# A change to a kernel

A Trainium2 kernel in raw Bass. Each change is traced through the code before it is run; then its result is given, and at the end why.

## The inputs

From the reference program:

~~~python
kernel_name = 'mk_xattn_ffn_d2_seqx_r8_d155b2'
~~~

The reference program's inputs, by name, type and shape:

~~~text
x: float32 [4, 512, 128]
ctx_768: float32 [4, 154, 96]
L0_xattn_Wq: float32 [128, 128]
L0_xattn_bq: float32 [128]
L0_xattn_Wk: float32 [96, 128]
L0_xattn_bk: float32 [128]
L0_xattn_Wv: float32 [96, 128]
L0_xattn_bv: float32 [128]
L0_xattn_Wo: float32 [128, 128]
L0_xattn_bo: float32 [128]
L0_ffn_wg: float32 [128, 8]
L0_ffn_W: float32 [8, 128, 128]
L0_ffn_b: float32 [8, 128]
L1_xattn_Wq: float32 [128, 512]
L1_xattn_Wk: float32 [96, 512]
L1_xattn_Wv: float32 [96, 512]
L1_xattn_Wo: float32 [512, 128]
L1_xattn_bo: float32 [128]
L1_ffn_gate_w: float32 [16, 128]
L1_ffn_bias_e: float32 [16]
L1_ffn_up_w: float32 [16, 64, 128]
L1_ffn_down_w: float32 [16, 128, 64]
L1_ffn_shared_up: float32 [256, 128]
L1_ffn_shared_down: float32 [128, 256]
~~~

## The kernel

This version passes the check below. Parts that the changes do not touch are left out, as marked.

~~~python
from contextlib import ExitStack
import concourse.bass as bass
from concourse import mybir
ALU = mybir.AluOpType
ACT = mybir.ActivationFunctionType
AX = mybir.AxisListType.X
F32 = mybir.dt.float32
BF16 = mybir.dt.bfloat16
U32 = mybir.dt.uint32
P = 128
B = 4
NQ = 512
QT = NQ // P
NK = 154
DC = 96
D = 128
H0, HD0 = 16, 8
GH = 4
CH = 5
ROWS = GH * NK
PAIRS0 = H0 // 2
SCALE0 = HD0 ** -0.5
TERMS = [(0, 0), (0, 1), (0, 2), (1, 0), (1, 1), (2, 0)]
KR = len(TERMS) * 2 * HD0
KM = KR + 2
ODD = 52
PW = 3 * P
# ... lines 28 to 31 left out
FIRST = [128 * j // NK for j in range(CH)]
WIDE = [min(128 * j + 127, ROWS - 1) // NK - FIRST[j] + 1 for j in range(CH)]
E0 = 8
CAP = B * NQ // E0
E1 = 16
NG = 4
HT = 10
RT = 8
UPS = [[0, 1, 2], [3, 4, 5], [6, 7], [8, 9]]
PAD = -1.0e30
HIT = 1.0e30
EPS = 1e-5
def build(nc, x, ctx, wk0, bk0, wv0, bv0, wq0, bq0, wo0, bo0, wg, we, be,
          wq1, wk1, wv1, wo1, bo1, gate_w, bias_e, up_w, down_w, sup_w, sdown_w,
          cf, cb, kones, out):
    qd = nc.dram_tensor("q_parts", [3, P, B, NQ], BF16, kind="Internal").ap()
    kd = nc.dram_tensor("k_parts", [3, P, B, NK], BF16, kind="Internal").ap()
    es = ExitStack()
    with es:
        def sb(name, shape, dt=F32):
            return es.enter_context(nc.sbuf_tensor(name, shape, dt))
# ... lines 53 to 59 left out
        before = cbs[:, P:2 * P]
# ... lines 61 to 99 left out
        v0 = sb("v0", [P, B, CH, 4, GH, HD0 + 1])
        k1 = sb("k1", [P, B, PAIRS1, 2, NK])
        v1 = sb("v1", [P, B, CH, G1, 2, HD1 + 1])
        mx = sb("mx", [P, QT, H0])
        negm = sb("negm", [H0, NQ], BF16)
        rec0 = sb("rec0", [P, QT, GH])
        hh = keys[:, 0:HT * NQ].rearrange("p (t n) -> p t n", n=NQ)
        mxr = big[:, 0:4 * NQ].rearrange("p (t n) -> p t n", n=NQ)
        rr = big[:, 4 * NQ:9 * NQ].rearrange("p (t n) -> p t n", n=NQ)
        gg = big[:, 9 * NQ:13 * NQ].rearrange("p (t n) -> p t n", n=NQ)
        q1T = big[:, 13 * NQ:14 * NQ].rearrange("p (r n) -> p r n", n=P)
        mx1 = sb("mx1", [P, PAIRS1, 2])
        work = sb("work", [P, 4 * G1 * CH * P])
        s1 = work[:, 0:2 * G1 * CH * P].rearrange("p (t c) -> p t c", t=2)
        pt1 = work[:, 2 * G1 * CH * P:].rearrange("p (t c) -> p t c", t=2)
        rec1 = sb("rec1", [P, G1, GH])
        ao1 = big[:, 14 * NQ:15 * NQ]
        aoT1 = big[:, 15 * NQ:16 * NQ].rearrange("p (c n) -> p c n", n=P)
        qr = work[:, 9 * NQ:10 * NQ]
        nat = work[:, 0:8 * NQ].rearrange("p (t n) -> p t n", n=NQ)
        nat_we = nat[:, 0:2, :].rearrange("p t (e h) -> p (t e) h", h=P)
        nat_up = nat[:, 2:4, :].rearrange("p t (e h) -> p (t e) h", h=P)
        nat_dn = nat[:, 4:6, :].rearrange("p t (e h) -> p (t e) h", h=P)
        nat_sup = nat[:, 6, 0:256].rearrange("p (t h) -> p t h", h=P)
        nat_sdn = nat[:, 6, 256:512].rearrange("p (t h) -> p t h", h=P)
        nat_gw = nat[0:E1, 7, 0:P]
        lsh = sb("lsh", [P, QT, E1])
        lex = sb("lex", [P, QT, E1])
        tick = sb("tick", [P, 2])
        col = sb("col", [P, QT])
        col2 = sb("col2", [P, QT])
        gate = sb("gate", [P, B, QT])
        top = sb("top", [P, QT, 8])
        pin = sb("pin", [P, QT, 16])
        eout = sb("eout", [P, QT, 20])
        pout, gout = eout[:, :, 0:16], eout[:, :, 0:12]
        mk = sb("mk", [P, QT, E0], BF16)
        loc = sb("loc", [P, QT, E0])
        carry = sb("carry", [P, B + 1, E0])
        part = sb("part", [P, QT, P], BF16)
        km = part[:, :, 0:E0]
        c3 = part[:, :, 0:3 * E1].rearrange("p t (s e) -> p t s e", s=3)
        cT = sb("cT", [P, B, NQ], BF16)
        kTf = sb("kTf", [E0, NQ])
        sco = sb("sco", [P, QT, E1])
        scb = sb("scb", [P, QT, E1])
        two = sb("two", [P, QT * NG, 6])
        gin = sb("gin", [P, QT, 12])
        gm = sb("gm", [P, QT, NG])
        ein = sb("ein", [P, QT, 20])
        cw = sb("cw", [P, QT, E1])
        ps = [es.enter_context(nc.psum_tensor(f"ps{n}", [P, 512], F32)) for n in range(8)]
        s = {n: es.enter_context(nc.semaphore(n)) for n in (
            "ld_ctx ld_x ld_cf ld_cb ld_b ld_w0 ld_w1 ld_nat ld_kones zeros padded ones_row kst_free "
            "ctxT_ps ctxT_in pads k0_ps k0_f k0_hi k0_r k0_mid k0_r2 k0_lo k_wr k_st c_pad k1_ps k1_lo k1_hi "
            "ctx4_in v_ps0 v_ps1 v0_in v1_in v_ones wt_ps wt_in "
            "q0_ps q0_f q0_hi q0_r q0_mid q0_r2 q0_lo q_wr q_st "
            "a_mp a_mx a_mT a_negm a_nm_st a_s a_exp a_pv a_rec a_nrm a_at a_ate a_op "
            "b_lg b_c b_sh b_ex b_mask b_pre b_loc b_keep b_kT b_kTb b_kTf b_bc b_mx b_mm b_bias "
            "c_q1 c_q1e c_qk c_mx c_sub c_tr c_exp c_pv c_rec c_nrm c_at c_ate c_op "
            "d_lg d_ex d_c d_c3 d_cTp d_cT d_up d_cb d_r d_g d_h d_dn out_wr "
            "xb0 xb2 r0 r1 r2 r3").split()}
        for k in range(4):
            for n in ("ln_st", "ln_ag", "ln_ve", "ln_rs", "ln_xn", "ln_xT", "ln_T"):
                s[f"{n}{k}"] = es.enter_context(nc.semaphore(f"{n}{k}"))
        s["ln_Tf1"] = es.enter_context(nc.semaphore("ln_Tf1"))
        s["ln_Tf3"] = es.enter_context(nc.semaphore("ln_Tf3"))
        def full(b, per, n, ring):
            return b * per + max(n + 1 - ring, 0)
        def phases(eng, first, step_a, step_b, step_c, step_d):
            with eng.Fori(0, B) as b:
                first(b)
            for step in (step_a, step_b, step_c, step_d):
                for i in range(QT):
                    step(0, None, i)
                with eng.Fori(1, B) as b:
                    for i in range(QT):
                        step(b, b - 1, i)
                for i in range(QT):
                    step(None, B - 1, i)
        RESID = {1: ("r0", 1), 2: ("r1", QT), 3: ("r2", QT)}
        block = es.enter_context(nc.Block())
        @block.sync
        def _(sp):
            sp.dma_start(ctxa, ctx.rearrange("b k c -> k b c")[0:P]).then_inc(s["ld_ctx"], 16)
            sp.dma_start(ctxb, ctx.rearrange("b k c -> k b c")[P:NK]).then_inc(s["ld_ctx"], 16)
            sp.dma_start(cfs[:], cf).then_inc(s["ld_cf"], 16)
            sp.dma_start(xs[:], x.rearrange("b (t p) d -> p (b t) d", p=P)).then_inc(s["ld_x"], 16)
            for dst, src in ((bo0s, bo0), (bo1s, bo1), (biases, bias_e)):
                sp.dma_start(dst[:], src.partition_broadcast(P)).then_inc(s["ld_b"], 16)
            sp.dma_start(wq1s[:], wq1).then_inc(s["ld_w1"], 16)
            sp.dma_start(wk1s, wk1).then_inc(s["ld_w1"], 16)
            sp.dma_start(wv1s, wv1).then_inc(s["ld_w1"], 16)
            sp.dma_start(wo1s[:], wo1.rearrange("(c p) n -> p c n", p=P)).then_inc(s["ld_w1"], 16)
            for n, have in enumerate(("k0_hi", "k0_mid", "k0_lo")):
                sp.wait_ge(s[have], 1)
                sp.dma_start(kd[n], kp[:, n, :].rearrange("p (b k) -> p b k", b=B)).then_inc(s["k_wr"], 16)
            sp.wait_ge(s["zeros"], 1)
            sp.wait_ge(s["k_wr"], 48)
            for t, (_, part) in enumerate(TERMS):
                for a in range(2):
                    for odd in range(2):
                        at = (t * 2 + a) * HD0
                        o = odd * ODD + a * NK
                        src = kd[part].rearrange("(r o a d) b k -> o a d b r k", o=2, a=2, d=HD0)[odd, a]
                        for b in range(B):
                            sp.dma_start(kst[at:at + HD0, b, odd:PAIRS0:2, o:o + NK],
                                         src[:, b]).then_inc(s["k_st"], 16)
            sp.dma_start(kst[KR:KM].rearrange("p b (r o) c -> p (b r) (o c)", o=2),
                         kones.unsqueeze(1).broadcast_to([2, B * PAIRS0 // 2, 2 * PW])).then_inc(s["ld_kones"], 16)
            def first(b):
                for n, have in enumerate(("q0_hi", "q0_mid", "q0_lo")):
                    sp.wait_ge(s[have], b + 1)
                    sp.dma_start(qd[n][:, b, :], qp[:, n, :]).then_inc(s["q_wr"], 16)
                sp.wait_ge(s["q_wr"], 48 * b + 48)
                for t, (part, _) in enumerate(TERMS):
                    sp.dma_start(qst[16 * t:16 * t + 16, b, :, :],
                                 qd[part].rearrange("(r q) b n -> q b r n", q=16)[:, b]).then_inc(s["q_st"], 16)
            def step_a(new, old, i):
                if new is not None and i == QT - 1:
                    sp.wait_ge(s["a_negm"], new + 1)
                    for a in range(2):
                        sp.dma_start(qst[KR + a:KR + a + 1, new, :, :],
                                     negm[a:H0:2, :]).then_inc(s["a_nm_st"], 16)
            def nothing(new, old, i):
                pass
            def step_d(new, old, i):
                if old is not None and i == QT - 1:
                    sp.wait_ge(s["r3"], old + 1)
                    sp.dma_start(out.rearrange("(b t p) d -> b p t d", b=B, p=P)[old],
                                 xs[:].rearrange("p (b t) d -> p b t d", b=B)[:, old]).then_inc(s["out_wr"], 16)
            phases(sp, first, step_a, nothing, nothing, step_d)
            sp.wait_ge(s["out_wr"], 16 * B)
        @block.gpsimd
        def _(pool):
            nc.gpsimd.memset(keys[0:KM, :].bitcast(U32), 0).then_inc(s["zeros"], 1)
            nc.gpsimd.memset(k1[:], 0.0).then_inc(s["padded"], 1)
            pool.wait_ge(s["ld_cf"], 16)
            def ln(k, b):
                pool.wait_ge(s[f"ln_ve{k}"], b + 1)
                nc.gpsimd.tensor_tensor(rstd[:, b, :], ve[:, b, :], minus_half, ALU.pow).then_inc(s[f"ln_rs{k}"], 1)
            def add_bias(k, b, bias, done):
                pool.wait_ge(s[f"ln_xn{k}"], QT * b + QT)
                xb = xs[:].rearrange("p (b t) d -> p b t d", b=B)[:, b]
                nc.gpsimd.tensor_tensor(xb, xb, bias[:].unsqueeze(1).broadcast_to([P, QT, D]), ALU.add)\
                    .then_inc(s[done], 1)
            pool.wait_ge(s["ld_b"], 48)
            def first(b):
                ln(0, b)
                pool.wait_ge(s["q0_hi"], b + 1)
                nc.gpsimd.tensor_tensor(qr, qf, qp[:, 0, :], ALU.subtract).then_inc(s["q0_r"], 1)
                pool.wait_ge(s["q0_mid"], b + 1)
                pool.wait_ge(s["q_wr"], 48 * b)
                nc.gpsimd.tensor_tensor(qp[:, 2, :], qr, qp[:, 1, :], ALU.subtract).then_inc(s["q0_lo"], 1)
                add_bias(0, b, bo0s, "xb0")
            def step_a(new, old, i):
                pass
            def step_b(new, old, i):
                if new is not None and i == 0:
                    ln(1, new)
            def step_c(new, old, i):
                if new is not None and i == 0:
                    ln(2, new)
                    add_bias(2, new, bo1s, "xb2")
            def step_d(new, old, i):
                if old is not None:
                    for j in ([0] if i == 0 else []) + ([i + 1] if i + 1 < QT else []):
                        for t in UPS[j]:
                            pool.wait_ge(s["d_r"], HT * old + t + 1)
                            pool.wait_ge(s["d_dn"], HT * old)
                            if t < RT:
                                pool.wait_ge(s["d_g"], RT * old + t + 1)
                            nc.gpsimd.tensor_tensor(hh[:, t, :], gg[:, t % 4, :] if t < RT else rr[:, t % 5, :],
                                                    rr[:, t % 5, :], ALU.mult).then_inc(s["d_h"], 1)
                if new is not None and i == 0:
                    ln(3, new)
            phases(pool, first, step_a, step_b, step_c, step_d)
        @block.scalar
        def _(act):
# ... lines 279 to 313 left out
            def lnT_out(k, b):
                act.wait_ge(s[f"ln_xT{k}"], b + 1)
                if k == 0:
                    act.wait_ge(s["q0_ps"], b)
                    nc.scalar.activation(lnTf[:], ps[0][:], ACT.Copy).then_inc(s["ln_T0"], 1)
                    return
                nc.scalar.activation(lnT[:, b, :], ps[0][:], ACT.Copy).then_inc(s[f"ln_T{k}"], 1)
                if k != 2:
                    act.wait_ge(s["b_lg" if k == 1 else "d_lg"], b)
                    nc.scalar.activation(lnTf[:], ps[0][:], ACT.Copy).then_inc(s[f"ln_Tf{k}"], 1)
            def first(b):
                lnT_out(0, b)
                act.wait_ge(s["q0_f"], b + 1)
                act.wait_ge(s["q_wr"], 48 * b)
                nc.scalar.activation(qp[:, 0, :], qf, ACT.Copy).then_inc(s["q0_hi"], 1)
                act.wait_ge(s["q0_r"], b + 1)
                nc.scalar.activation(qp[:, 1, :], qr, ACT.Copy).then_inc(s["q0_mid"], 1)
                act.wait_ge(s["v_ps1"], b + 1)
                for j in range(CH):
                    bank, at = ((6, 0), (6, 256), (7, 0), (7, 256), (6, 128))[j]
                    v = ps[bank][:, at:at + G1 * WIDE[j] * HD1].rearrange("p (g w d) -> p g w d", g=G1, w=WIDE[j])
                    for w in range(WIDE[j]):
                        nc.scalar.activation(v1[:, b, j, :, w, 0:HD1], v[:, :, w, :], ACT.Copy,
                                             scale=winmask[:, j, w:w + 1]).then_inc(s["v1_in"], 1)
            def step_a(new, old, i):
                if old is not None:
# ... lines 340 to 344 left out
                    if i == QT - 1:
                        act.wait_ge(s["a_at"], old + 1)
                        nc.scalar.activation(aoT0[:], ps[1][:], ACT.Copy).then_inc(s["a_ate"], 1)
                if new is not None and i == QT - 1:
                    act.wait_ge(s["a_mT"], new + 1)
                    act.wait_ge(s["a_nm_st"], 32 * new)
# ... lines 351 to 365 left out
            def step_c(new, old, i):
                def q1_out(b, i):
                    act.wait_ge(s["c_q1"], QT * b + i + 1)
                    act.wait_ge(s["c_qk"], 16 * b + 4 * i)
                    nc.scalar.activation(q1T.rearrange("p r n -> p (r n)"), ps[0][:], ACT.Copy).then_inc(s["c_q1e"], 1)
                def exps(b, i):
                    for u in range(3):
                        n = 3 * i + u
                        c = 512 if u < 2 else 256
                        act.wait_ge(s["c_tr"], 12 * b + n + 1)
                        act.wait_ge(s["c_pv"], full(b, 2 * QT, 2 * i + 1, 4))
                        nc.scalar.activation(pt1[:, i % 2, 512 * u:512 * u + c], ps[4 + n % 2][:, 0:c], ACT.Exp,
                                             scale=SCALE1).then_inc(s["c_exp"], 1)
                if old is not None:
# ... lines 380 to 387 left out
                    if i < QT - 2:
                        q1_out(old, i + 2)
                if new is not None and i == 0:
                    lnT_out(2, new)
            def step_d(new, old, i):
# ... lines 393 to 398 left out
                if new is not None:
# ... lines 400 to 405 left out
                    if i == 3:
                        act.wait_ge(s["d_cTp"], new + 1)
                        nc.scalar.activation(cT[:, new, :], ps[0][:, 0:256].bitcast(BF16), ACT.Copy)\
                            .then_inc(s["d_cT"], 1)
            phases(act, first, step_a, step_b, step_c, step_d)
        @block.tensor
        def _(pe):
# ... lines 413 to 435 left out
                   ctxT[0:DC, h * 2 * NK:(h + 1) * 2 * NK], start=True, stop=True).then_inc(s["k1_ps"], 1)
            pe.wait_ge(s["ld_nat"], 128)
            blocks_of = ([[nat_we[:, 4 * n + e, :] for e in range(4)] for n in range(2)]
                   + [[nat_up[:, 4 * n + e, :] for e in range(4)] for n in range(2)]
                   + [[nat_sup[:, e, :] for e in range(2)]]
                   + [[nat_dn[:, 4 * n + e, :] for e in range(4)] for n in range(2)]
                   + [[nat_sdn[:, e, :] for e in range(2)]])
            for n, blocks in enumerate(blocks_of):
                if n >= 2:
                    pe.wait_ge(s["wt_in"], n - 1)
                for e, w in enumerate(blocks):
                    last = nc.tensor.transpose(ps[2 + n % 2][:, e * P:(e + 1) * P], w, ident)
                last.then_inc(s["wt_ps"], 1)
            pe.wait_ge(s["wt_in"], 7)
            nc.tensor.transpose(ps[2][:, 0:E1], nat_gw, ident[0:E1, 0:E1]).then_inc(s["wt_ps"], 1)
            pe.wait_ge(s["k1_lo"], 8)
            pe.wait_ge(s["k1_hi"], 8)
            pe.wait_ge(s["ld_cb"], 16)
            def ln(k, b):
                for i in range(QT):
                    pe.wait_ge(s[f"ln_xn{k}"], QT * b + i + 1)
                    last = nc.tensor.transpose(ps[0][:, i * P:(i + 1) * P], xn[:, i, :], ident)
                last.then_inc(s[f"ln_xT{k}"], 1)
            def first(b):
                pe.wait_ge(s["ln_T0"], b)
                ln(0, b)
                pe.wait_ge(s["ln_T0"], b + 1)
                pe.wait_ge(s["q0_f"], b)
                mm(ps[1][:], wq0s[:], lnTf[:], start=True, stop=True).then_inc(s["q0_ps"], 1)
                pe.wait_ge(s["ctx4_in"], b + 1)
                pe.wait_ge(s["v0_in"], CH * b)
                for j in range(CH):
                    last = mm(ps[4 + j // 4][:, j % 4 * P:j % 4 * P + P], ctx4[:, j * P:(j + 1) * P], wv0s,
                              start=True, stop=True)
                last.then_inc(s["v_ps0"], 1)
                pe.wait_ge(s["v1_in"], 8 * b)
                for j in (0, 4, 1, 2, 3):
                    bank, at = ((6, 0), (6, 256), (7, 0), (7, 256), (6, 128))[j]
                    n = WIDE[j] * HD1
                    rhs = wv1s.rearrange("p (g c) -> p g c", g=G1)[:, :, FIRST[j] * HD1:FIRST[j] * HD1 + n]
                    last = mm(ps[bank][:, at:at + G1 * n].rearrange("p (g c) -> p g c", g=G1),
                              ctx4[0:DC, j * P:(j + 1) * P], rhs, start=True, stop=True)
                last.then_inc(s["v_ps1"], 1)
            PARTS = [[(0, 0)], [(0, P)], [(0, 2 * P), (1, 0)], [(1, P)], [(1, 2 * P)]]
            def step_a(new, old, i):
                def maxima(p):
                    n = PAIRS0 * i + p
                    o = p % 2 * ODD
                    pe.wait_ge(s["a_mx"], full(new, PAIRS0 * QT, n, 2))
                    mm(ps[2 + p % 2][:, 0:2 * NK], qst[0:KR, new, p, i * P:(i + 1) * P],
                       kst[0:KR, new, p, o:o + 2 * NK], start=True, stop=True).then_inc(s["a_mp"], 1)
                def scores(j):
                    n = CH * i + j
                    pe.wait_ge(s["a_exp"], full(old, CH * 4, n, 2))
                    for q, (e, c) in enumerate(PARTS[j]):
                        last = mm(ps[4 + n % 2][:], kst[:, old, 2 * i + e, c:c + P], qst[:, old, 2 * i + e, :],
                                  start=(q == 0), stop=(q == len(PARTS[j]) - 1))
                    last.then_inc(s["a_s"], 1)
                def values(j):
                    n = CH * i + j
                    pe.wait_ge(s["a_exp"], CH * 4 * old + n + 1)
                    if j == 0:
                        pe.wait_ge(s["a_nrm"], full(old, 4, i, 2))
                    for q in range(QT):
                        last = mm(ps[6 + i % 2][:, 36 * q:36 * q + 36], pt0[:, n % 4, q * P:(q + 1) * P],
                                  v0[:, old, j, i].rearrange("p a d -> p (a d)"),
                                  start=(j == 0 and q == 0), stop=(j == CH - 1), skip_group_check=True)
                    last.then_inc(s["a_pv"], 1)
                if new is not None and i == 0:
                    pe.wait_ge(s["q_st"], 96 * new + 96)
                    if isinstance(new, int):
                        pe.wait_ge(s["k_st"], 16 * 24 * B)
                        pe.wait_ge(s["wt_in"], 9)
                        pe.wait_ge(s["ln_T0"], B)
                        pe.wait_ge(s["q0_f"], B)
                        pe.wait_ge(s["v0_in"], CH * B)
                        pe.wait_ge(s["v1_in"], 8 * B)
                if old is not None and i == 0:
                    pe.wait_ge(s["a_nm_st"], 32 * old + 32)
                    pe.wait_ge(s["ld_kones"], 16)
                    pe.wait_ge(s["v_ones"], B)
                order = [[0, 1], [2, 3], [4, 5], [6], [7]]
                if old is not None:
                    scores(0)
                    scores(1)
                for j in range(CH):
                    if new is not None:
                        for p in order[j]:
                            maxima(p)
                    if old is not None:
                        values(j)
                        if j + 2 < CH:
                            scores(j + 2)
                if i == QT - 1:
                    if old is not None:
                        pe.wait_ge(s["a_nrm"], 4 * old + 4)
                        pe.wait_ge(s["r0"], old)
                        for q in range(QT):
                            last = nc.tensor.transpose(ps[1][:, q * P:(q + 1) * P], ao0[:, q, :], ident)
                        last.then_inc(s["a_at"], 1)
                    if new is not None:
                        pe.wait_ge(s["a_mx"], PAIRS0 * QT * (new + 1))
                        pe.wait_ge(s["a_negm"], new)
                        for q in range(QT):
                            last = nc.tensor.transpose(ps[0][0:H0, q * P:(q + 1) * P], mx[:, q, :], ident)
                        last.then_inc(s["a_mT"], 1)
                    if old is not None:
                        pe.wait_ge(s["a_ate"], old + 1)
                        for q in range(QT):
                            last = mm(ps[1][:, q * P:(q + 1) * P], aoT0[:, q * P:(q + 1) * P], wo0s[:],
                                      start=True, stop=True)
                        last.then_inc(s["a_op"], 1)
            def step_b(new, old, i):
                def spread(e):
                    pe.wait_ge(s["b_mx"], full(old, E0, e, 2))
                    mm(ps[4 + e % 2][:], sel8[:, e, :], cT[:, old, :], start=True, stop=True).then_inc(s["b_bc"], 1)
                if old is not None:
                    if i == 0:
                        if isinstance(old, int):
                            pass
                        pe.wait_ge(s["b_kTb"], old + 1)
                        spread(0)
                        spread(1)
                        pe.wait_ge(s["b_kTf"], old + 1)
                        pe.wait_ge(s["r1"], QT * old)
                        for q in range(QT):
                            last = mm(ps[6][:, q * P:(q + 1) * P], kTf[:, q * P:(q + 1) * P], bes[:],
                                      start=(q == 0), stop=False, skip_group_check=True)
                        last.then_inc(s["b_bias"], 1)
                    if i < QT - 1:
                        spread(2 * i + 2)
                        spread(2 * i + 3)
                    for e in (2 * i, 2 * i + 1):
                        pe.wait_ge(s["b_mx"], E0 * old + e + 1)
                        for q in range(QT):
                            last = mm(ps[6][:, q * P:(q + 1) * P], mxr[:, e % 4, q * P:(q + 1) * P], weT[:, e, :],
                                      start=False, stop=(e == E0 - 1), skip_group_check=True)
                        last.then_inc(s["b_mm"], 1)
                if new is not None:
                    if i == 0:
                        if isinstance(new, int):
                            pe.wait_ge(s["r0"], B)
                            pe.wait_ge(s["a_negm"], B)
                        pe.wait_ge(s["b_kTf"], new)
                        ln(1, new)
                    if i == 1:
                        pe.wait_ge(s["ln_Tf1"], new + 1)
                        for q in range(QT):
                            last = mm(ps[0][:, q * E0:(q + 1) * E0], lnTf[:, q * P:(q + 1) * P], wgs[:],
                                      start=True, stop=True)
                        last.then_inc(s["b_lg"], 1)
                    if i == 2:
                        pe.wait_ge(s["b_mask"], new + 1)
                        mm(ps[0][:, 0:QT * E0], before, mk[:].rearrange("p t e -> p (t e)"),
                           start=True, stop=False, skip_group_check=True)
                        for q in range(QT):
                            last = mm(ps[0][:, (q + 1) * E0:(QT + 1) * E0].rearrange("p (t e) -> p t e", e=E0),
                                      onesb, mk[:, q:q + 1, :].broadcast_to([P, QT - q, E0]),
                                      start=False, stop=(q == QT - 1), skip_group_check=True)
                        last.then_inc(s["b_pre"], 1)
                    if i == 3:
                        pe.wait_ge(s["b_keep"], new + 1)
                        for q in range(QT):
                            last = nc.tensor.transpose(ps[0][:, 64 * q:64 * q + 64].bitcast(BF16), part[:, q, :], identb)
                        last.then_inc(s["b_kT"], 1)
            def step_c(new, old, i):
                def queries(b, i):
                    pe.wait_ge(s["ln_T2"], b + 1)
                    pe.wait_ge(s["c_q1e"], QT * b + i)
                    for p in range(PAIRS1):
                        last = mm(ps[0][:, p * P:(p + 1) * P], wq1s[:, p * P:(p + 1) * P],
                                  lnT[:, b, i * P:(i + 1) * P], start=True, stop=True)
                    last.then_inc(s["c_q1"], 1)
                def scores(b, i):
                    pe.wait_ge(s["c_q1e"], QT * b + i + 1)
                    for p in range(PAIRS1):
                        n = PAIRS1 * i + p
                        pe.wait_ge(s["c_sub"], full(b, 16, n, 2))
                        mm(ps[2 + p % 2][:, 0:2 * NK], q1T[:, p, :], k1[:, b, p].rearrange("p a k -> p (a k)"),
                           start=True, stop=True).then_inc(s["c_qk"], 1)
                def turn(b, i):
                    pe.wait_ge(s["c_sub"], 16 * b + 4 * i + 4)
                    for u in range(3):
                        n = 3 * i + u
                        pe.wait_ge(s["c_exp"], full(b, 12, n, 2))
                        for c in range(4 if u < 2 else 2):
                            last = nc.tensor.transpose(ps[4 + n % 2][:, c * P:(c + 1) * P],
                                                       s1[:, i % 2, (4 * u + c) * P:(4 * u + c + 1) * P], ident)
                        last.then_inc(s["c_tr"], 1)
                def values(b, i):
                    for g in range(G1):
                        pe.wait_ge(s["c_nrm"], full(b, 2 * QT, 2 * i + g, 2))
                        for j in range(CH):
                            c = CH * g + j
                            pe.wait_ge(s["c_exp"], 12 * b + 3 * i + c // 4 + 1)
                            f, w = FIRST[j], WIDE[j]
                            last = mm(ps[6 + g][:, f * 65:(f + w) * 65], pt1[:, i % 2, c * P:(c + 1) * P],
                                      v1[:, b, j, g, 0:w, :].rearrange("p w d -> p (w d)"),
                                      start=(j == 0), stop=(j == CH - 1), skip_group_check=True)
                        last.then_inc(s["c_pv"], 1)
                if old is not None:
                    if i == 0:
                        pe.wait_ge(s["c_pad"], 1)
                        queries(old, 0)
                        scores(old, 0)
                        turn(old, 0)
                        queries(old, 1)
                    if i < QT - 1:
                        scores(old, i + 1)
                    values(old, i)
                    if i < QT - 1:
                        turn(old, i + 1)
                    pe.wait_ge(s["c_nrm"], 2 * QT * old + 2 * i + 2)
                    pe.wait_ge(s["r2"], QT * old + i)
                    for c in range(4):
                        last = nc.tensor.transpose(ps[1][:, c * P:(c + 1) * P], ao1[:, c * P:(c + 1) * P], ident)
                    last.then_inc(s["c_at"], 1)
                    if i < QT - 2:
                        queries(old, i + 2)
                    pe.wait_ge(s["c_ate"], QT * old + i + 1)
                    for c in range(4):
                        last = mm(ps[1][:, 0:D], aoT1[:, c, :], wo1s[:, c, :], start=(c == 0), stop=(c == 3))
                    last.then_inc(s["c_op"], 1)
                if new is not None and i == 0:
                    if isinstance(new, int):
                        pe.wait_ge(s["r1"], QT * B)
                    else:
                        pe.wait_ge(s["c_q1e"], QT * old + 3)
                    ln(2, new)
                if new is not None and old is not None and i == 0:
                    pe.wait_ge(s["ln_T2"], new + 1)
            def step_d(new, old, i):
                def up(t):
                    pe.wait_ge(s["d_r"], full(old, HT, t, 2))
                    mm(ps[2 + t % 2][:], upT[:, t, :], lnT[:, old, :], start=True, stop=True).then_inc(s["d_up"], 1)
                    if t < RT:
                        pe.wait_ge(s["d_g"], full(old, RT, t, 2))
                        mm(ps[4 + t % 2][:], sel48[:, t, :], cT[:, old, :], start=True, stop=True).then_inc(s["d_cb"], 1)
                if old is not None:
                    if i == 0:
                        pe.wait_ge(s["d_cT"], old + 1)
                        for t in UPS[0]:
                            up(t)
                        pe.wait_ge(s["r3"], old)
                    if i < QT - 1:
                        for t in UPS[i + 1]:
                            up(t)
                    for t in UPS[i]:
                        pe.wait_ge(s["d_h"], HT * old + t + 1)
                        for q in range(QT):
                            last = mm(ps[6][:, q * P:(q + 1) * P], hh[:, t, q * P:(q + 1) * P], dnT[:, t, :],
                                      start=(t == 0 and q == 0), stop=(t == HT - 1), skip_group_check=True)
                        last.then_inc(s["d_dn"], 1)
                if new is not None:
                    if i == 0:
                        if isinstance(new, int):
                            pe.wait_ge(s["r2"], QT * B)
                        pe.wait_ge(s["d_cT"], new)
                        ln(3, new)
                    if i == 1:
                        pe.wait_ge(s["ln_Tf3"], new + 1)
                        for q in range(QT):
                            last = mm(ps[0][:, q * E1:(q + 1) * E1], lnTf[:, q * P:(q + 1) * P], gateT[:],
                                      start=True, stop=True)
                        last.then_inc(s["d_lg"], 1)
                    if i == 3:
                        pe.wait_ge(s["d_c3"], new + 1)
                        for q in range(QT):
                            last = nc.tensor.transpose(ps[0][:, 64 * q:64 * q + 64].bitcast(BF16), part[:, q, :], identb)
                        last.then_inc(s["d_cTp"], 1)
            phases(pe, first, step_a, step_b, step_c, step_d)
        @block.vector
        def _(dve):
            tt, ts, stt = nc.vector.tensor_tensor, nc.vector.tensor_scalar, nc.vector.scalar_tensor_tensor
            v = nc.vector
            class Chain:
                def __init__(self, name, base, per):
                    self.sem, self.base, self.per, self.n = s[name], base * per, per, 0
                def __call__(self, ins):
                    self.n += 1
                    ins.then_inc(self.sem, 1)
                    dve.wait_ge(self.sem, self.base + self.n)
                def add(self, ins):
                    self.n += 1
                    ins.then_inc(self.sem, 1)
                def wait(self):
                    dve.wait_ge(self.sem, self.base + self.n)
                def hold(self):
                    self.add(v.memset(tick[:, 1:2], 0.0))
            v.memset(ctxT[DC:DC + 1, :], 1.0).then_inc(s["ones_row"], 1)
            v.memset(ctx4[:, ROWS:CH * P], 0.0)
            v.memset(part[:], 0.0)
            v.memset(pin[:], PAD)
            v.memset(gin[:], PAD)
            v.memset(ein[:], PAD)
            v.memset(carry[:, 0, :], 0.0).then_inc(s["pads"], 1)
            for n in range(2):
                dve.wait_ge(s["k0_ps"], n + 1)
                v.tensor_copy(kf[:, n * 2 * NK:(n + 1) * 2 * NK], ps[4 + n][:, 0:2 * NK]).then_inc(s["k0_f"], 1)
            dve.wait_ge(s["k0_hi"], 1)
            tt(kr, kf, kp[:, 0, :], ALU.subtract).then_inc(s["k0_r"], 1)
            dve.wait_ge(s["k0_mid"], 1)
            tt(kp[:, 2, :], kr, kp[:, 1, :], ALU.subtract).then_inc(s["k0_lo"], 1)
            dve.wait_ge(s["padded"], 1)
            for n in range(2 * PAIRS1):
                p, h = n // 2, n % 2
                dve.wait_ge(s["k1_ps"], n + 1)
                v.tensor_copy(k1[64:P, 2 * h:2 * h + 2, p, 1, :],
                              ps[4 + n % 4][64:P, 0:2 * NK].rearrange("p (b k) -> p b k", b=2)).then_inc(s["k1_hi"], 1)
            dve.wait_ge(s["ld_cf"], 16)
            for b in range(B):
                v.tensor_copy(v0[:, b, :, :, :, HD0], headmask.unsqueeze(2).broadcast_to([P, CH, 4, GH]))
                v.tensor_copy(v1[:, b, :, :, :, HD1], winmask.unsqueeze(2).broadcast_to([P, CH, G1, 2]))\
                    .then_inc(s["v_ones"], 1)
            dve.wait_ge(s["ld_x"], 16)
            dve.wait_ge(s["ctxT_in"], 2)
            dve.wait_ge(s["ones_row"], 1)
            dve.wait_ge(s["ld_w0"], 112)
            dve.wait_ge(s["ld_b"], 48)
            dve.wait_ge(s["pads"], 1)
            def ln(k, b):
                xb = xs[:].rearrange("p (b t) d -> p b t d", b=B)[:, b]
                if k:
                    name, per = RESID[k]
                    dve.wait_ge(s[name], per * b + per)
                dve.wait_ge(s[f"ln_xn{k}"], QT * b)
                if k and isinstance(b, int):
                    dve.wait_ge(s[f"ln_xn{k - 1}"], QT * B)
                    dve.wait_ge(s[f"ln_xT{k - 1}"], B)
                for i in range(QT):
                    v.bn_stats(st[:, i, :], xb[:, i, :]).then_inc(s[f"ln_st{k}"], 1)
                dve.wait_ge(s[f"ln_st{k}"], QT * b + QT)
                v.memset(tick[:, 0:1], 0.0).then_inc(s[f"ln_ag{k}"], 1)
                for i in range(QT):
                    v.bn_aggr(mv[:, i, :], st[:, i, :]).then_inc(s[f"ln_ag{k}"], 1)
                dve.wait_ge(s[f"ln_ag{k}"], (QT + 1) * b + QT + 1)
                ts(ve[:, b, :], mv[:, :, 1], EPS, None, ALU.add).then_inc(s[f"ln_ve{k}"], 1)
                dve.wait_ge(s[f"ln_rs{k}"], b + 1)
                dve.wait_ge(s[f"ln_xT{k}"], b)
                for i in range(QT):
                    ts(xn[:, i, :], xb[:, i, :], mv[:, i, 0:1], rstd[:, b, i:i + 1], ALU.subtract, ALU.mult)\
                        .then_inc(s[f"ln_xn{k}"], 1)
            def first(b):
                ln(0, b)
                dve.wait_ge(s["v_ps1"], b)
                v.tensor_copy(ctx4[:, 0:ROWS].rearrange("p (a k) -> p a k", a=GH),
                              ctxT[:].rearrange("p (b k) -> p b k", b=B)[:, b].unsqueeze(1)
                              .broadcast_to([DC + 1, GH, NK])).then_inc(s["ctx4_in"], 1)
                dve.wait_ge(s["q0_ps"], b + 1)
                dve.wait_ge(s["q0_r"], b)
                dve.wait_ge(s["q0_hi"], b)
                ts(qf, ps[1][:], bq0s[:], None, ALU.add).then_inc(s["q0_f"], 1)
                dve.wait_ge(s["v_ps0"], b + 1)
                for j in range(CH):
                    src = ps[4 + j // 4][:, j % 4 * P:j % 4 * P + P]
                    tt(v0[:, b, j, :, :, 0:HD0], src.rearrange("p (g a d) -> p g a d", g=4, a=GH),
                       headmask[:, j, :].unsqueeze(1).unsqueeze(3).broadcast_to([P, 4, GH, HD0]), ALU.mult)\
                        .then_inc(s["v0_in"], 1)
            def step_a(new, old, i):
                if new is not None:
                    for p in range(PAIRS0):
                        dve.wait_ge(s["a_mp"], PAIRS0 * QT * new + PAIRS0 * i + p + 1)
                        if p == 0 and i == 0:
                            dve.wait_ge(s["a_mT"], new)
                        v.reduce_max(mx[:, i, 2 * p:2 * p + 2],
                                     ps[2 + p % 2][:, 0:2 * NK].rearrange("p (a k) -> p a k", a=2), AX)\
                            .then_inc(s["a_mx"], 1)
                if old is not None:
                    dve.wait_ge(s["a_pv"], 4 * CH * old + CH * i + CH)
                    o = ps[6 + i % 2][:, 0:QT * 36].rearrange("p (q a d) -> p q a d", q=QT, a=GH)
                    dve.wait_ge(s["a_nrm"], 4 * old + i)
                    v.reciprocal(rec0[:], o[:, :, :, HD0]).then_inc(s["a_rec"], 1)
                    dve.wait_ge(s["a_rec"], 4 * old + i + 1)
                    dve.wait_ge(s["a_at"], old)
                    tt(ao0[:].rearrange("p q (g a d) -> p q g a d", g=4, a=GH)[:, :, i], o[:, :, :, 0:HD0],
                       rec0[:].unsqueeze(3).broadcast_to([P, QT, GH, HD0]), ALU.mult).then_inc(s["a_nrm"], 1)
                    if i == QT - 1:
                        dve.wait_ge(s["a_op"], old + 1)
                        dve.wait_ge(s["xb0"], old + 1)
                        xb = xs[:].rearrange("p (b t) d -> p b (t d)", b=B)[:, old]
                        tt(xb, ps[1][:], xb, ALU.add).then_inc(s["r0"], 1)
            def step_b(new, old, i):
                if old is not None:
                    for j in ([0] if i == 0 else []) + ([i + 1] if i + 1 < QT else []):
                        for e in (2 * j, 2 * j + 1):
                            dve.wait_ge(s["b_bc"], E0 * old + e + 1)
                            dve.wait_ge(s["b_mm"], full(old, E0, e, 4))
                            tt(mxr[:, e % 4, :], ps[4 + e % 2][:], lnT[:, old, :], ALU.mult).then_inc(s["b_mx"], 1)
                    if i == QT - 1:
                        dve.wait_ge(s["b_mm"], E0 * old + E0)
                        xb = xs[:].rearrange("p (b t) d -> p b t d", b=B)[:, old]
                        for q in range(QT):
                            stt(xb[:, q, :], ps[6][:, q * P:(q + 1) * P], gate[:, old, q:q + 1], xb[:, q, :],
                                ALU.mult, ALU.add).then_inc(s["r1"], 1)
                if new is None:
                    return
                if i == 0:
# ... lines 833 to 864 left out
            def step_c(new, old, i):
                def shift(b, i):
                    for p in range(PAIRS1):
                        n = PAIRS1 * i + p
                        dve.wait_ge(s["c_qk"], 16 * b + n + 1)
                        raw = ps[2 + p % 2][:, 0:2 * NK].rearrange("p (a k) -> p a k", a=2)
                        dve.wait_ge(s["c_sub"], full(b, 16, n, 4))
                        v.reduce_max(mx1[:, p, :], raw, AX).then_inc(s["c_mx"], 1)
                        dve.wait_ge(s["c_mx"], 16 * b + n + 1)
                        dve.wait_ge(s["c_tr"], full(b, 12, 3 * i + 2, 6))
                        at = p // 2 * CH * P + p % 2 * 2 * NK
                        tt(s1[:, i % 2, at:at + 2 * NK].rearrange("p (a k) -> p a k", a=2), raw,
                           mx1[:, p, :].unsqueeze(2).broadcast_to([P, 2, NK]), ALU.subtract).then_inc(s["c_sub"], 1)
                if i == 0 and old is None:
                    v.memset(s1.rearrange("p t (g c) -> p t g c", g=G1)[:, :, :, ROWS:CH * P], 0.0)\
                        .then_inc(s["c_pad"], 1)
                if old is not None:
# ... lines 882 to 897 left out
                    tt(xb, ps[1][:, 0:D], xb, ALU.add).then_inc(s["r2"], 1)
                if new is not None and i == 0:
                    ln(2, new)
            def step_d(new, old, i):
# ... lines 902 to 917 left out
                if i == 1:
# ... lines 919 to 960 left out
                    assert c.n == c.per
            phases(dve, first, step_a, step_b, step_c, step_d)
def _consts():
    import numpy as np
    import ml_dtypes
    cf = np.zeros((P, P + 34), np.float32)
# ... lines 967 to 989 left out
_INS = ["x", "ctx_768", "L0_xattn_Wk", "L0_xattn_bk", "L0_xattn_Wv", "L0_xattn_bv", "L0_xattn_Wq", "L0_xattn_bq",
# ... lines 991 to 993 left out
def kernel(**inputs):
    import numpy as _np
    import concourse.bacc as _bacc
    from concourse import mybir as _mybir
    from concourse.bass_utils import run_bass_kernel_spmd as _run
    nc = _bacc.Bacc("TRN2", target_bir_lowering=False, num_devices=1)
    arrays, args = {}, []
    for name in _INS:
        a = _np.ascontiguousarray(inputs[name])
        arrays[f"in_{name}"] = a
        args.append(nc.dram_tensor(f"in_{name}", a.shape, _mybir.dt.from_np(a.dtype), kind="ExternalInput").ap())
    for name, a in zip(("const_f", "const_b", "const_k"), _consts()):
        arrays[name] = a
        args.append(nc.dram_tensor(name, a.shape, _mybir.dt.from_np(a.dtype), kind="ExternalInput").ap())
    args.append(nc.dram_tensor("out", (B * NQ, D), F32, kind="ExternalOutput").ap())
# ... lines 1009 to 1012 left out
~~~

## The check

Each version is built for the chip and then run in the instruction-level simulator with its race detector on. The run must end, and the outputs must be finite and agree with the reference within bounds. A version can fail by a data race, a semaphore race, a deadlock, NaN or inf, wrong values, a read of memory that it has not written, or a refusal by the build. The simulator fills memory that was never written with NaN and refuses most reads of bytes that still belong to an earlier tile.

## Change 1, to the kernel above

~~~diff
--- before.py
+++ after.py
@@ -167,12 +167,15 @@
         def full(b, per, n, ring):
             return b * per + max(n + 1 - ring, 0)
         def phases(eng, first, step_a, step_b, step_c, step_d):
-            with eng.Fori(0, B) as b:
+            first(0)
+            with eng.Fori(1, B) as b:
                 first(b)
             for step in (step_a, step_b, step_c, step_d):
                 for i in range(QT):
                     step(0, None, i)
-                with eng.Fori(1, B) as b:
+                for i in range(QT):
+                    step(1, 0, i)
+                with eng.Fori(2, B) as b:
                     for i in range(QT):
                         step(b, b - 1, i)
                 for i in range(QT):
@@ -503,7 +506,7 @@
                     last.then_inc(s["a_pv"], 1)
                 if new is not None and i == 0:
                     pe.wait_ge(s["q_st"], 96 * new + 96)
-                    if isinstance(new, int):
+                    if old is None:
                         pe.wait_ge(s["k_st"], 16 * 24 * B)
                         pe.wait_ge(s["wt_in"], 9)
                         pe.wait_ge(s["ln_T0"], B)
@@ -573,7 +576,7 @@
                         last.then_inc(s["b_mm"], 1)
                 if new is not None:
                     if i == 0:
-                        if isinstance(new, int):
+                        if old is None:
                             pe.wait_ge(s["r0"], B)
                             pe.wait_ge(s["a_negm"], B)
                         pe.wait_ge(s["b_kTf"], new)
@@ -657,7 +660,7 @@
                         last = mm(ps[1][:, 0:D], aoT1[:, c, :], wo1s[:, c, :], start=(c == 0), stop=(c == 3))
                     last.then_inc(s["c_op"], 1)
                 if new is not None and i == 0:
-                    if isinstance(new, int):
+                    if old is None:
                         pe.wait_ge(s["r1"], QT * B)
                     else:
                         pe.wait_ge(s["c_q1e"], QT * old + 3)
@@ -688,7 +691,7 @@
                         last.then_inc(s["d_dn"], 1)
                 if new is not None:
                     if i == 0:
-                        if isinstance(new, int):
+                        if old is None:
                             pe.wait_ge(s["r2"], QT * B)
                         pe.wait_ge(s["d_cT"], new)
                         ln(3, new)
@@ -759,7 +762,7 @@
                     name, per = RESID[k]
                     dve.wait_ge(s[name], per * b + per)
                 dve.wait_ge(s[f"ln_xn{k}"], QT * b)
-                if k and isinstance(b, int):
+                if k and isinstance(b, int) and b == 0:
                     dve.wait_ge(s[f"ln_xn{k - 1}"], QT * B)
                     dve.wait_ge(s[f"ln_xT{k - 1}"], B)
                 for i in range(QT):
~~~

### Trace

1. The diff, hunk by hunk.
 - `phases`: `first(0)` is emitted on its own and the loop becomes `Fori(1, B)`. In each step phase `step(1, 0, i)` for i = 0..3 is emitted on its own and the loop becomes `Fori(2, B)`. All five engines use it.
 - PE `step_a`: the guard of the waits on `k_st`, `wt_in`, `ln_T0`, `q0_f`, `v0_in`, `v1_in` becomes `old is None`.
 - PE `step_b`: the guard of the waits on `r0`, `a_negm` becomes `old is None`.
 - PE `step_c`: the guard choosing `r1` or `c_q1e` becomes `old is None`.
 - PE `step_d`: the guard of the wait on `r2` becomes `old is None`.
 - DVE `ln`: the guard of the waits on `ln_xn{k-1}` and `ln_xT{k-1}` gains `b == 0`.
 No buffer, bank, semaphore or shape is added.

2. Trips of `phases`, B = 4. Before: `first` ran for b = 0,1,2,3 in a loop; each step ran (0,None), then (1,0),(2,1),(3,2) in a loop, then (None,3). After: `first(0)`, then b = 1,2,3; each step runs (0,None), (1,0) unrolled, (2,1),(3,2) in a loop, then (None,3). Both sequences have four firsts and five step pairs, in the same order, each pair over i = 0..3. None is lost or doubled. All five engines (`sp`, `pool`, `act`, `pe`, `dve`) call the same `phases`, so none peels differently from another.

3. Does `first` hold for a Python 0? Its waits become constants: SP `q0_hi` >= 1, then `q_wr` >= 48*0+48 = 48; pool `q_wr` >= 0; ACT `q0_ps` >= 0 and `v_ps1` >= 1; PE `ln_T0` >= 0, then >= 1, `q0_f` >= 0, `v0_in` >= 0; DVE `v_ps1` >= 0, `q0_ps` >= 1. These equal the first trip's former register values. A constant wait of 0 already occurs in the kernel, for instance `full(0, PAIRS0 * QT, 0, 2)` = max(0+1-2, 0) = 0 in `maxima`. Trip b = 1 in the loop then asks `q_wr` >= 96 and `ln_T0` >= 1 then 2, and trip 3 asks `q_wr` >= 192, which is 4*48. Counts stay continuous across the peel.

4. Do the indices in `first(0)` select the same operands? `v0[:, b, j, :, :, 0:HD0]` is [128,4,4,8] at b = 0. `xs[...][:, b]` with an int already occurs in `ln(1, 0)`. `src[:, b]` with an int already occurs in the `k_st` loop, and `v0[:, old, j, i]` with `old` = 3 in the tail. The DMA `qst[16 * t:16 * t + 16, b, :, :]` has 16 partitions by 8 by 512 on both sides, as each register trip has. `ln(0, 0)` on DVE has k = 0, so neither `if k` branch is taken. The shapes and bytes are those of the former trip.

5. PE `step_a` guard. Old form: true for `new` an int, which before was only new = 0. New form: `new is not None and i == 0` and `old is None`, again only new = 0. If the old test had stayed, (1,0) would have repeated waits that already hold; it did not stay. At (1,0), i = 0: `q_st` >= 192 is met because all four firsts on SP issue 6 DMAs of 16 each, 384 in total; `a_nm_st` >= 32 comes from SP's two DMAs after `a_negm` >= 1. In the tail new is None, so the block is skipped. The emitted waits match the former ones.

6. Can (1,0) of step a deadlock now that it is unrolled? SP issues the new = 0 `negm` DMAs in (0,None), i = 3, after `a_negm` >= 1. PE provides `a_mT` at the end of (0,None), i = 3, after `a_mx` >= 32, which DVE reaches with 8 maxima in each of four i. Within (1,0), `scores(0)` waits `a_exp` >= full(0,20,0,2) = 0, and `scores(2)` waits `a_exp` >= 1. PE's second `a_mT` waits `a_mx` >= 64 and `a_negm` >= 1. SP's step (1,0), i = 3 waits `a_negm` >= 2. This is the former order with constants in place of registers, and no cross wait is added.

7. PE `step_b` guard. At (0,None), `r0` >= 4 and `a_negm` >= 4 hold before `ln(1,0)` reuses bank 0. At (1,0), only `b_kTf` >= 1 is asked, as in the former loop trip. Bank 0's later users stay covered: step a is finished from (0,None) on, since `r0` reached 4. The leftover `if isinstance(old, int): pass` emits nothing.

8. PE `step_c` guard is the one with an else. Had the int test remained, new = 1 would take `r1` >= 16 and lose `c_q1e` >= QT*old+3. With `old is None`: (0,None) takes `r1` >= 16; (1,0) takes `c_q1e` >= 3; (2,1) takes 7; (3,2) takes 11. At (1,0), i = 0, queries 0 and 1 were issued, and query 2 by `if i < QT - 2: queries(old, i + 2)`. So bank 0 holds query 2 until ACT's third `q1_out`, which `c_q1e` >= 3 records, before `ln(2, 1)` transposes into it. ACT calls `q1_out(old, i + 2)` before `lnT_out(2, new)`, so the third increment does not depend on the new transposes. No hang, and the bank is drained first. The following `ln_T2` >= new+1 = 2 wait is guarded by both being non-None and is unaltered.

9. PE `step_d` guard: (0,None) waits `r2` >= 16; (1,0) waits `d_cT` >= 1 then runs `ln(3, 1)`, whose transposes also wait `ln_xn3`. Same as the former register trip.

10. DVE `ln` with `b == 0`. The printed call with nonzero k, `ln(2, new)`, passes `new`. For k = 2, b = 0: `ln_xn1` >= 16 and `ln_xT1` >= 4, emitted as before. For b = 1 they are skipped, as when b was a register. Would skipping expose `xn` or `st`? The b = 0 wait already established all of layer k-1 on this queue, and b = 1 adds `ln_xn{k}` >= 4, then `ln_xT{k}` >= 1 before `xn` is rewritten. Closed by those two lines. The short circuit means a register is never compared with 0.

11. Other type tests and once-only code. The `c_pad` memset in DVE `step_c` is guarded by `i == 0 and old is None`, so it still runs once and PE's `c_pad` >= 1 still has a single increment. `Chain` multiplies `base * per`, valid for int 1 as it was for 0. `full` uses plain arithmetic on b, valid for both kinds. Parts of `step_a`, `step_b`, `step_c`, `step_d`, `_consts` and `kernel` are left out and cannot be checked.

12. Same-engine hazards: does an unrolled trip lose an ordering that the loop branch gave? The Trainium skill says on VectorE that neither the DRAIN nor a sequencer-only instruction such as a branch is a data fence; the printed orders between trips rest on semaphores such as `a_nrm` >= 4*old+i and `ln_xn`, which are retained. SBUF and PSUM allocations do not grow; only the instruction streams do.

13. Weighing. Every printed guard reproduces the former executed sequence, with the same counts and operands. The riskiest access is `ln(2, 1)` writing bank 0 at the unrolled (1,0) of step c, closed by `pe.wait_ge(s["c_q1e"], QT * old + 3)`, still chosen because `old` is 0 and not None. The residual risk is an unseen type test in the omitted lines. The forecast is a pass.

Verdict before the run: it passes the check (chance of passing: 95 in 100).

### Result

The version passed the check.

## Why change 1 passed

A near version failed with a data race:

~~~text
PsumBankConflict: PSUM bank conflict (core 0): PE WRITE(ps0) and the earlier Activation READ(ps0) both use PSUM bank 0, partitions 0-31, and nothing orders them: the earlier instruction is Activation instruction #200 and engine PE is only synchronized with Activation instructions through #199.
Prior Instruction I-1107 : ACT Activation wait:S[c_qk]>=8 out=[dt.float32@big_set+6656:[[8192, 128], [1, 512]]] in=[dt.float32@ps0_set:[[512, 128], [1, 512]], 0, 1, 0] func=ActivationFunctionType.Copy  update:S[c_q1e]++1
[cut]
~~~

From that version to this one:

~~~diff
--- before.py
+++ after.py
@@ -507,5 +507,5 @@
                 if new is not None and i == 0:
                     pe.wait_ge(s["q_st"], 96 * new + 96)
-                    if isinstance(new, int):
+                    if old is None:
                         pe.wait_ge(s["k_st"], 16 * 24 * B)
                         pe.wait_ge(s["wt_in"], 9)
@@ -577,5 +577,5 @@
                 if new is not None:
                     if i == 0:
-                        if isinstance(new, int):
+                        if old is None:
                             pe.wait_ge(s["r0"], B)
                             pe.wait_ge(s["a_negm"], B)
@@ -661,5 +661,5 @@
                     last.then_inc(s["c_op"], 1)
                 if new is not None and i == 0:
-                    if isinstance(new, int):
+                    if old is None:
                         pe.wait_ge(s["r1"], QT * B)
                     else:
@@ -692,5 +692,5 @@
                 if new is not None:
                     if i == 0:
-                        if isinstance(new, int):
+                        if old is None:
                             pe.wait_ge(s["r2"], QT * B)
                         pe.wait_ge(s["d_cT"], new)
@@ -763,5 +763,5 @@
                     dve.wait_ge(s[name], per * b + per)
                 dve.wait_ge(s[f"ln_xn{k}"], QT * b)
-                if k and isinstance(b, int):
+                if k and isinstance(b, int) and b == 0:
                     dve.wait_ge(s[f"ln_xn{k - 1}"], QT * B)
                     dve.wait_ge(s[f"ln_xT{k - 1}"], B)
~~~

The change peels the first trip, so `step(1, 0, i)` now gets `new` as a Python 1. The tests `isinstance(new, int)` stood for "first step of the phase"; after the peel they are true for new = 1 too. The place that could break is PE `step_c`, the only such test with an `else`. With `if old is None`, the step (1, 0) still takes `pe.wait_ge(s["c_q1e"], QT * old + 3)`, that is >= 3. This waits for ACT's third `q1_out`, which reads bank 0, before `ln(2, new)` transposes into `ps[0]`.

The near version kept `isinstance(new, int)`, so (1, 0) waited on `r1` >= 16, long since met, and lost the `c_q1e` wait. Its message fits: the prior instruction is the ACT copy out of `ps0` with `wait:S[c_qk]>=8`, which is `16 * b + 4 * i` at b = 0, i = 2, the third query tile, incrementing `c_q1e`. PE knew ACT only through the instruction before it. The PE writer is not named; likely it is the first transpose of `ln(2, 1)`.

The rule is in the message and the PSUM skill page: two engines on one bank and quadrant must be ordered. The other four changed tests only drop repeated waits from (1, 0), and remove no needed one.

On a chip. No chip run of this version is shown, and a pass in the simulator leaves that open.

The trace in hindsight. The forecast was right. Step 8 decided it: it found the one test with an else, computed `c_q1e` >= 3, and said what an int test would lose, which the near version's message confirms. Its values 3, 7 and 11 recount correctly, as do 384 for `q_st` and 192 for `q_wr`. Step 12 credits the Trainium skill with more than it says, since the VectorE page denies that the DRAIN is a data fence but says of a loop's branch only that it does not count in the rule for held instructions. Step 11 notes left-out lines; the pass settles that doubt for the simulator only.

To carry over. When a loop trip is peeled in a kernel that uses `isinstance(index, int)` to mean "first step", check each such test, above all one with an `else`, for a wait that the newly constant trip would lose.
